# A change to a kernel

A Trainium2 kernel in Tile. Each change is traced through the code before it is run; then its result is given, and at the end why.

## The inputs

The reference program's inputs, by name, type and shape:

~~~text
x: float32 [4, 512, 256]
ctx_2048: float32 [4, 1024, 512]
mask_S_fk1: float32 [512]
mask_S_fk0: float32 [512]
L0_xattn_Wq: float32 [256, 1024]
L0_xattn_Wk: float32 [512, 1024]
L0_xattn_Wv: float32 [512, 1024]
L0_xattn_Wo: float32 [1024, 256]
L0_xattn_bo: float32 [256]
L0_xattn_token_indices_A: int32 [2]
L0_xattn_token_indices_B: int32 [2]
L1_xattn_wq: float32 [256, 256]
L1_xattn_wk: float32 [512, 64]
L1_xattn_wv: float32 [512, 64]
L1_xattn_wo: float32 [256, 256]
L1_xattn_norm_w: float32 [256]
L2_xattn_Wq: float32 [256, 1024]
L2_xattn_Wk: float32 [512, 1024]
L2_xattn_Wv: float32 [512, 1024]
L2_xattn_Wo: float32 [1024, 256]
L2_xattn_bo: float32 [256]
L2_xattn_token_indices_A: int32 [2]
L2_xattn_token_indices_B: int32 [2]
L3_xattn_Wq: float32 [256, 1024]
L3_xattn_Wk: float32 [512, 1024]
L3_xattn_Wv: float32 [512, 1024]
L3_xattn_Wo: float32 [1024, 256]
L3_xattn_bo: float32 [256]
L3_xattn_token_indices_A: int32 [2]
L3_xattn_token_indices_B: int32 [2]
~~~

## The kernel

This version passes the check below.

~~~python
from contextlib import ExitStack
import concourse.bass as bass
import concourse.tile as tile
from concourse import mybir
from concourse.masks import make_identity
from concourse._compat import with_exitstack
FP = mybir.dt.float32
BF = mybir.dt.bfloat16
I32 = mybir.dt.int32
AF = mybir.ActivationFunctionType
ALU = mybir.AluOpType
AX = mybir.AxisListType
PSUM = bass.MemoryType.PSUM
P = 128
B, S, C = 4, 512, 256
T, CT = 1024, 512
NI = S // P
NT = T // P
KC = C // P
KT = CT // P
EPS = 1e-5
SUPPRESS = 20.0
class Group:
    def __init__(self, **kw):
        self.__dict__.update(kw)
        self.masked = self.l != 1
        self.rows = [slice(64 * j, 64 * (j + 1)) for j in range(2)]
        self.name = f"{self.l}_{self.b}_{self.u}"
def units(b):
    out = []
    for l in range(4):
        for u in range(8):
            out.append(
                Group(l=l, b=b, u=u, p=u, r=u // 2, h=u % 2, first=u == 0, last=u == 7)
            )
    return out
TURNS = (
    "0000000011000010101010110000000011000001010101010100101011111100"
    "1101010101010101011011111001010101001100010100111111110011111111"
)
def order():
    streams = [units(0) + units(2), units(1) + units(3)]
    return [streams[int(s)].pop(0) for s in TURNS]
@with_exitstack
def kernel_body(ctx: ExitStack, tc: tile.TileContext, a: dict, out: bass.AP):
    nc = tc.nc
    def pool(name, **kw):
        return ctx.enter_context(tc.tile_pool(name=name, bufs=1, **kw))
    sb = pool("sb")
    ps = pool("ps", space=PSUM)
    def t_(shape, tag, name, bufs=1, dtype=FP):
        return sb.tile(shape, dtype, tag=tag, name=name, bufs=bufs)
    ps_all = ps.tile([P, 4, 1024], FP, tag="ps", name="ps")
    places = [0, 1, 2, 3]
    class Place:
        def __init__(self):
            self.n = places.pop(0)
            self.ap = ps_all[:, self.n, :]
        def back(self):
            places.append(self.n)
    st_all = t_([P, 2, NT + 1, 2 * S], "st", "st")
    def st_slot(n):
        return st_all[:, n // (NT + 1), n % (NT + 1), :]
    ctx.enter_context(tc.manual_schedule())
    ident = t_([P, P], "ident", "ident")
    make_identity(nc, ident)
    ones = t_([P, P], "ones", "ones")
    nc.vector.memset(ones, 1.0)
    eps = t_([P, 1], "eps", "eps")
    nc.vector.memset(eps, EPS)
    sel = t_([P, 4, 32], "sel", "sel")
    nc.vector.tensor_copy(
        sel, ident.rearrange("p (g d) -> p g d", d=32)[:, :, 16:17].to_broadcast([P, 4, 32])
    )
    def one_row(j):
        t = ident[:, j : j + 1]
        return t
    part = t_([P, 5], "part", "part")
    for n in range(3):
        nc.vector.tensor_tensor(part[:, n : n + 1], one_row(n), one_row(3 + n), ALU.add)
        nc.vector.tensor_tensor(part[:, n : n + 1], part[:, n : n + 1], one_row(64 + n), ALU.add)
        nc.vector.tensor_tensor(part[:, n : n + 1], part[:, n : n + 1], one_row(67 + n), ALU.add)
    for n in range(2):
        nc.vector.reduce_sum(part[:, 3 + n : 4 + n], ident[:, 3 * n : 3 * n + 3], axis=AX.X)
        rest = t_([P, 1], "rest", f"rest{n}")
        nc.vector.reduce_sum(rest, ident[:, 64 + 3 * n : 64 + 3 * n + 3], axis=AX.X)
        nc.vector.tensor_tensor(part[:, 3 + n : 4 + n], part[:, 3 + n : 4 + n], rest, ALU.add)
    aug_q = t_([P, S], "aug_q", "aug_q", dtype=BF)
    aug_k = {}
    MASKED = (0, 2, 3)
    NX = 4 * len(MASKED)
    FAR = 4.0 * T
    rank = t_([P, NX], "rank", "rank")
    key_rows = {}
    def order_keys():
        tok_i = t_([P, NX], "tok_i", "tok_i", dtype=I32)
        for i, l in enumerate(MASKED):
            for j, n in enumerate("AB"):
                at = 4 * i + 2 * j
                (nc.sync, nc.scalar, nc.gpsimd)[i].dma_start(
                    out=tok_i[:, at : at + 2],
                    in_=a[f"L{l}_xattn_token_indices_{n}"].partition_broadcast(P),
                )
        def room(n, k=NX):
            return st_slot(17)[:, n * 256 : n * 256 + k]
        def square(n):
            return room(n, NX * NX).rearrange("p (j i) -> p j i", i=NX)
        def of_j(t):
            return t.rearrange("p (j o) -> p j o", o=1).to_broadcast([P, NX, NX])
        def of_i(t):
            return t.rearrange("p (o i) -> p o i", o=1).to_broadcast([P, NX, NX])
        tok, valid, first, far = (t_([P, NX], n, n) for n in ("tok", "valid", "first", "far"))
        pos, key = t_([P, NT], "pos", "pos"), t_([P, NT], "key", "key")
        col, some = t_([P, 1], "col", "col"), t_([P, 4], "some", "some")
        before = square(0)
        nc.gpsimd.iota(
            before, pattern=[[1, NX], [-1, NX]], base=0, channel_multiplier=0,
            allow_small_or_imprecise_dtypes=True,
        )
        nc.gpsimd.iota(
            pos, pattern=[[P, NT]], base=0, channel_multiplier=1, allow_small_or_imprecise_dtypes=True
        )
        nc.vector.tensor_copy(tok, tok_i)
        nc.vector.tensor_scalar(far, tok, 0.0, float(T), ALU.is_lt, ALU.mult)
        nc.vector.tensor_tensor(tok, tok, far, ALU.add)
        nc.vector.tensor_scalar(valid, tok, 0.0, None, ALU.is_ge)
        nc.vector.scalar_tensor_tensor(valid, tok, float(T), valid, ALU.is_lt, ALU.mult)
        same = square(1)
        nc.vector.tensor_tensor(same, of_j(tok), of_i(tok), ALU.is_equal)
        nc.vector.scalar_tensor_tensor(same, before, 0.5, same, ALU.is_gt, ALU.mult)
        nc.vector.tensor_reduce(first, same, AX.X, ALU.max)
        nc.vector.scalar_tensor_tensor(first, first, 0.5, valid, ALU.is_lt, ALU.mult)
        nc.vector.tensor_tensor(same, of_j(tok), of_i(tok), ALU.is_gt)
        nc.vector.tensor_tensor(same, same, of_i(first), ALU.mult)
        nc.vector.reduce_sum(rank, same, axis=AX.X)
        nc.vector.reduce_sum(some[:, 0:1], first, axis=AX.X)
        nc.vector.tensor_tensor(far, tok, rank, ALU.subtract)
        nc.vector.scalar_tensor_tensor(far, far, -FAR, first, ALU.add, ALU.mult)
        nc.vector.tensor_scalar(far, far, FAR, None, ALU.add)
        nc.vector.tensor_copy(col, pos[:, 0:1])
        nc.vector.tensor_scalar(pos, pos, some[:, 0:1], None, ALU.subtract)
        beyond = room(2, NT * NX).rearrange("p (t j) -> p t j", j=NX)
        nc.vector.tensor_tensor(
            beyond, pos.rearrange("p (t o) -> p t o", o=1).to_broadcast([P, NT, NX]),
            far.rearrange("p (o j) -> p o j", o=1).to_broadcast([P, NT, NX]), ALU.is_ge,
        )
        nc.vector.reduce_sum(key, beyond, axis=AX.X)
        nc.vector.tensor_tensor(key, key, pos, ALU.add)
        nc.vector.tensor_scalar(far, rank, col, None, ALU.is_equal)
        nc.vector.tensor_tensor(far, far, first, ALU.mult)
        nc.vector.tensor_tensor(far, far, tok, ALU.mult)
        nc.vector.reduce_sum(some[:, 1:2], far, axis=AX.X)
        nc.vector.tensor_scalar(some[:, 2:3], pos[:, 0:1], 0.0, None, ALU.is_ge)
        nc.vector.scalar_tensor_tensor(
            key[:, 0:1], key[:, 0:1], some[:, 2:3], some[:, 1:2], ALU.mult, ALU.add
        )
        for b in range(B):
            key_rows[b] = t_([P, NT], f"key_rows{b}", f"key_rows{b}", dtype=I32)
            nc.vector.tensor_scalar(key_rows[b], key, float(T * b), None, ALU.add)
        nc.vector.scalar_tensor_tensor(rank, rank, 1.0, valid, ALU.add, ALU.mult)
        nc.vector.tensor_scalar(rank, rank, 1.0, None, ALU.subtract)
    def load_masks():
        def st_tile(name, shape, _n=[8]):
            _n[0] += 1
            return st_slot(_n[0])[:, 0 : shape[1]]
        m = st_tile("mask", (P, S))
        nc.vector.memset(m, 0.0)
        for j in range(2):
            for n, name in enumerate(("mask_S_fk1", "mask_S_fk0")):
                nc.sync.dma_start(
                    out=m[64 * j + 3 * n : 64 * j + 3 * n + 3, :], in_=a[name].partition_broadcast(3)
                )
        nc.vector.tensor_scalar(m, m, 1.0, SUPPRESS, ALU.subtract, ALU.mult)
        total = st_tile("mask_total", (P, S))
        nc.vector.memset(total, 0.0)
        for n in range(3):
            low = st_tile(f"mask_bf{n}", (P, S)).bitcast(BF)[:, 0:S]
            nc.vector.tensor_copy(low, m)
            wide = st_tile(f"mask_wide{n}", (P, S))
            nc.vector.tensor_copy(wide, low)
            nc.vector.scalar_tensor_tensor(
                total, wide, part[:, n : n + 1], total, ALU.mult, ALU.add
            )
            if n < 2:
                nc.vector.tensor_tensor(m, m, wide, ALU.subtract)
        nc.vector.tensor_copy(aug_q, total)
    def make_keys():
        key = st_slot(15)[:, 0:P]
        nc.gpsimd.iota(
            key, pattern=[[1, P]], base=0, channel_multiplier=0, allow_small_or_imprecise_dtypes=True
        )
        for i, l in enumerate(MASKED):
            at = []
            for j in range(2):
                t = st_slot(15 + i // 2)[:, (1 + 2 * (i % 2) + j) * P : (2 + 2 * (i % 2) + j) * P]
                one, two = (rank[:, 4 * i + 2 * j + n : 4 * i + 2 * j + n + 1] for n in range(2))
                nc.vector.tensor_scalar(t, key, one, None, ALU.is_equal)
                nc.vector.scalar_tensor_tensor(t, key, two, t, ALU.is_equal, ALU.max)
                at.append(t)
            nc.vector.scalar_tensor_tensor(at[0], at[1], 0.5, at[0], ALU.is_lt, ALU.mult)
            nc.vector.tensor_scalar(at[0], at[0], part[:, 3:4], None, ALU.mult)
            aug_k[l] = t_([P, P], f"aug_k{l}", f"aug_k{l}", dtype=BF)
            nc.vector.scalar_tensor_tensor(
                aug_k[l], at[1], part[:, 4:5], at[0], ALU.mult, ALU.add
            )
    columns = {}
    def load_column(name):
        t = t_([P, KC], "col" + name, "col" + name)
        nc.sync.dma_start(out=t, in_=a[name].rearrange("(k p) -> p k", p=P))
        columns[name] = t
    xs, ctx_t = {}, {}
    def new_state(l, b):
        xs[l, b] = t_([P, KC, S], "x", f"x_{l}_{b}", bufs=5)
        return xs[l, b]
    def load_parts(b, first):
        at_slot = [-1]
        def raw_tile(name, shape):
            if not first:
                return t_(list(shape), "stage", name)
            at_slot[0] += 1
            return st_slot(at_slot[0]).rearrange("p (i c) -> p i c", i=shape[1])
        def part_x():
            raw = raw_tile(f"xraw{b}", (P, NI, C))
            nc.sync.dma_start(out=raw, in_=a["x"][b].rearrange("(i p) c -> p i c", p=P))
            def rest():
                x = new_state(0, b)
                w = Place()
                m = w.ap
                for kc in range(KC):
                    for i in range(NI):
                        nc.tensor.transpose(
                            m[:, kc * S + i * P : kc * S + (i + 1) * P],
                            raw[:, i, kc * P : (kc + 1) * P], ident,
                        )
                return lambda: (nc.scalar.copy(x, m.rearrange("p (k q) -> p k q", q=S)), w.back())
            return rest
        def part_ctx(n):
            if n == 0:
                ctx_t[b] = t_([P, KT, T], "ctx", f"ctx{b}", bufs=3)
            raw = raw_tile(f"craw_{b}_{n}", (P, 2, CT))
            for i in range(2):
                nc.gpsimd.indirect_dma_start(
                    out=raw[:, i, :], out_offset=None,
                    in_=a["ctx_2048"].rearrange("b t c -> (b t) c"),
                    in_offset=bass.IndirectOffsetOnAxis(
                        ap=key_rows[b][:, 2 * n + i : 2 * n + i + 1], axis=0
                    ),
                )
            def rest():
                w = Place()
                m = w.ap
                for k in range(KT):
                    for i in range(2):
                        nc.tensor.transpose(
                            m[:, (2 * k + i) * P : (2 * k + i + 1) * P],
                            raw[:, i, k * P : (k + 1) * P], ident,
                        )
                def evacuate():
                    nc.scalar.copy(
                        ctx_t[b][:, :, 2 * n * P : 2 * (n + 1) * P],
                        m.rearrange("p (k q) -> p k q", q=2 * P),
                    )
                    w.back()
                return evacuate
            return rest
        context = [lambda n=n: part_ctx(n) for n in range(4)]
        return [part_x] + context if first else context + [part_x]
    def w_tile(g, n, kk, bufs):
        return t_([P, kk, P], f"w{n}", f"w{n}_{g.name}", bufs=bufs)
    def load_k(g):
        if g.masked or g.first:
            g.wk = load_kv(g, "k")
    def load_kv(g, n):
        w = w_tile(g, n, KT, 2)
        if g.masked:
            nc.sync.dma_start(
                out=w,
                in_=a[f"L{g.l}_xattn_W{n}"][:, g.p * P : (g.p + 1) * P].rearrange("(k p) c -> p k c", p=P),
            )
        else:
            nc.gpsimd.memset(w, 0.0)
            for k in range(KT):
                nc.sync.dma_start(
                    out=w[:, k, :].rearrange("p (g d) -> p g d", d=32)[:, :, 0:16],
                    in_=a[f"L1_xattn_w{n}"][k * P : (k + 1) * P, :].rearrange("p (g d) -> p g d", d=16),
                )
        return w
    def load_qvo(g):
        if g.masked or g.first:
            g.wv = load_kv(g, "v")
        if g.masked:
            cols = slice(g.p * P, (g.p + 1) * P)
            g.wq = w_tile(g, "q", KC, 2)
            nc.sync.dma_start(
                out=g.wq, in_=a[f"L{g.l}_xattn_Wq"][:, cols].rearrange("(k p) c -> p k c", p=P)
            )
            g.wo = t_([P, C], "wo", f"wo_{g.name}", bufs=5)
            nc.sync.dma_start(out=g.wo, in_=a[f"L{g.l}_xattn_Wo"][cols, :])
        elif g.h == 0:
            g.wq = w_tile(g, "q", KC, 2)
            nc.gpsimd.memset(g.wq, 0.0)
            for k in range(KC):
                nc.sync.dma_start(
                    out=g.wq[:, k, :].rearrange("p (g d) -> p g d", d=32)[:, :, 0:16],
                    in_=a["L1_xattn_wq"][k * P : (k + 1) * P, :].rearrange(
                        "p (g r d) -> p g r d", r=4, d=16
                    )[:, :, g.r, :],
                )
        else:
            g.wo = t_([P, C], "wo", f"wo_{g.name}", bufs=5)
            nc.gpsimd.memset(g.wo, 0.0)
            for i in range(4):
                at = 64 * i + 16 * g.r
                nc.sync.dma_start(out=g.wo[32 * i : 32 * i + 16, :], in_=a["L1_xattn_wo"][at : at + 16, :])
    gq = {}
    def k_half(g, n):
        if not g.masked:
            return k_grouped(g, n)
        if n == 0:
            g.kt = t_([P, T], "kt", f"kt_{g.name}", bufs=2)
        w = Place()
        m = w.ap[:, 0:512]
        for k in range(KT):
            nc.tensor.matmul(
                m, lhsT=g.wk[:, k, :], rhs=ctx_t[g.b][:, k, n * 512 : (n + 1) * 512],
                start=(k == 0), stop=(k == KT - 1),
            )
        return lambda: (nc.scalar.copy(g.kt[:, n * 512 : (n + 1) * 512], m), w.back())
    def k_grouped(g, h):
        if h == 0:
            g.kts = [t_([P, T // 2], f"kt1{i}", f"kt1{i}_{g.name}") for i in range(2)]
            g.kt = g.kts[0]
        w = Place()
        m = w.ap[:, 0:512]
        for k in range(KT):
            for odd in range(2):
                nc.tensor.matmul(
                    m[64 * odd : 64 * (odd + 1), :], lhsT=g.wk[:, k, 64 * h : 64 * (h + 1)],
                    rhs=ctx_t[g.b][:, k, :].rearrange("p (i e q) -> p e i q", e=2, q=P)[:, odd],
                    start=(k == 0), stop=(k == KT - 1),
                )
        return lambda: (nc.scalar.copy(g.kts[h], m), w.back())
    def v_half(g, n):
        if n == 0:
            g.v = t_([P, NT, P], "v" if g.masked else "v1", f"v_{g.name}", bufs=2 if g.masked else 1)
        w = Place()
        m = w.ap[:, 0:512]
        for t in range(4):
            for k in range(KT):
                nc.tensor.matmul(
                    m[:, t * P : (t + 1) * P],
                    lhsT=ctx_t[g.b][:, k, (4 * n + t) * P : (4 * n + t + 1) * P], rhs=g.wv[:, k, :],
                    start=(k == 0), stop=(k == KT - 1),
                )
        def evacuate():
            nc.scalar.copy(g.v[:, 4 * n : 4 * n + 4, :], m.rearrange("p (t q) -> p t q", q=P))
            w.back()
            if not g.masked:
                v = g.v.rearrange("p t (g d) -> p t g d", d=32)
                nc.vector.memset(v[:, 4 * n : 4 * n + 4, :, 16:17], 1.0)
        return evacuate
    def project_q(g):
        if g.masked:
            g.qt = t_([P, S], "qt", f"qt_{g.name}", bufs=2)
        else:
            g.qts = [t_([P, S], f"qt1{i}", f"qt1{i}_{g.name}") for i in range(2)]
            g.qt = g.qts[0]
        x = xs[g.l, g.b] if g.masked else gq[g.b, "xn"]
        w = Place()
        m = w.ap[:, 0:S]
        for k in range(KC):
            nc.tensor.matmul(m, lhsT=g.wq[:, k, :], rhs=x[:, k, :], start=(k == 0), stop=(k == KC - 1))
        def evacuate():
            if g.masked:
                nc.scalar.mul(g.qt, m, 0.125)
            else:
                for h in range(2):
                    here, there = (slice(64 * i, 64 * (i + 1)) for i in (h, 1 - h))
                    nc.scalar.mul(g.qts[h][here, :], m[here, :], 0.25)
                    nc.sync.dma_start(out=g.qts[h][there, :], in_=g.qts[h][here, :])
            w.back()
        return evacuate
    def reciprocal_rows(out_, in_, room):
        turned = room[:, 0:S]
        short = t_([P, S // 32, 1], "short", f"short{len(turns)}")
        turns.append(0)
        nc.vector.transpose(turned, in_)
        nc.vector.reciprocal(short, turned.rearrange("p (c r) -> p c r", r=32)[:, :, 0:1])
        nc.vector.transpose(
            out_.rearrange("p (c r) -> p c r", r=32), short.to_broadcast([P, S // 32, 32])
        )
    turns = []
    def norm_square(b):
        gq[b, "xn"] = t_([P, KC, S], "xn", f"xn{b}")
        nc.scalar.activation(gq[b, "xn"], xs[1, b], AF.Square)
    def rms_norm(b, room):
        x, xn, nw = xs[1, b], gq[b, "xn"], columns["L1_xattn_norm_w"]
        w = Place()
        m = w.ap[:, 0:S]
        for k in range(KC):
            nc.tensor.matmul(m, lhsT=ones, rhs=xn[:, k, :], start=(k == 0), stop=(k == KC - 1))
        def evacuate():
            inv = t_([P, S], "stage", f"inv{b}")
            nc.scalar.activation(inv, m, AF.Sqrt, bias=eps, scale=1.0 / C)
            w.back()
            reciprocal_rows(inv, inv, room)
            for k in range(KC):
                nc.vector.scalar_tensor_tensor(
                    xn[:, k, :], x[:, k, :], nw[:, k : k + 1], inv, ALU.mult, ALU.mult
                )
        return evacuate
    def scores_grouped(g, between):
        for i in range(NT // 2):
            ws = [Place(), Place()]
            for odd in range(2):
                for j in range(2):
                    rows = slice(64 * odd + 32 * j, 64 * odd + 32 * (j + 1))
                    nc.tensor.matmul(
                        ws[odd].ap[:, j * S : (j + 1) * S], lhsT=g.kt[rows, i * P : (i + 1) * P],
                        rhs=g.qt[rows, :], start=True, stop=True,
                    )
            for odd in range(2):
                keep_logits(g, 2 * i + odd, ws[odd])
            if between:
                between.pop(0)()
    def keep_logits(g, t, w):
        nc.scalar.copy(g.st[t], w.ap)
        w.back()
        if t:
            nc.vector.tensor_tensor(g.mx, g.st[0] if t == 1 else g.mx, g.st[t], ALU.max)
    def scores(g, between):
        g.st = [st_slot((NT + 1) * g.ring + t) for t in range(NT)]
        g.mx = st_slot((NT + 1) * g.ring + NT)
        if not g.masked:
            return scores_grouped(g, between)
        for t in range(NT):
            w = Place()
            m = w.ap
            keys = slice(t * P, (t + 1) * P)
            for j in range(2):
                nc.tensor.matmul(
                    m[:, j * S : (j + 1) * S], lhsT=g.kt[g.rows[j], keys], rhs=g.qt[g.rows[j], :],
                    start=True, stop=t > 0,
                )
            if t == 0:
                for j in range(2):
                    nc.tensor.matmul(
                        m[:, j * S : (j + 1) * S], lhsT=aug_k[g.l][g.rows[j], keys],
                        rhs=aug_q[g.rows[j], :], start=False, stop=True,
                    )
            keep_logits(g, t, w)
    def attend(g, blocks=range(NT)):
        if blocks[0] == 0:
            g.place = Place()
            g.po, g.psum = g.place.ap[:, 0:S], g.place.ap[:, S : 2 * S]
        for t in blocks:
            for j in range(2):
                rows = g.rows[j]
                if not g.masked:
                    rows = slice(64 * g.h + 32 * j, 64 * g.h + 32 * (j + 1))
                at, first, last = rows, 0, NT - 1
                if not g.masked:
                    at = slice(64 * (t % 2) + 32 * j, 64 * (t % 2) + 32 * (j + 1))
                    first, last = t % 2, NT - 2 + t % 2
                nc.tensor.matmul(
                    g.po[at, :], lhsT=g.v[:, t, rows], rhs=g.st[t][:, j * S : (j + 1) * S],
                    start=(t == first), stop=(t == last),
                )
    def keep_out(g):
        if g.h == 0:
            gq[g.b, "o"] = t_([P, S], "o1", f"o1_{g.name}")
        half = gq[g.b, "o"][64 * g.h : 64 * (g.h + 1), :]
        nc.scalar.copy(half, g.po[0:64, :])
        nc.vector.tensor_tensor(half, half, g.po[64:128, :], ALU.add)
        if g.h == 0:
            g.place.back()
    def sums(g):
        if g.masked:
            for j in range(2):
                nc.tensor.matmul(
                    g.psum[g.rows[j], :], lhsT=ones[:, 0:64], rhs=g.acc[:, j * S : (j + 1) * S],
                    start=True, stop=True,
                )
        else:
            nc.tensor.matmul(
                g.psum, lhsT=sel.rearrange("p g d -> p (g d)"), rhs=gq[g.b, "o"], start=True, stop=True
            )
    def max_rows(g):
        g.mcol = t_([P, 2 * NI], "mcol", f"mcol_{g.name}", bufs=2)
        w = Place()
        m = w.ap
        for n in range(2 * NI):
            nc.tensor.transpose(m[:, n * P : (n + 1) * P], g.mx[:, n * P : (n + 1) * P], ident)
        nc.vector.tensor_reduce(g.mcol, m.rearrange("p (n k) -> p n k", k=P), AX.X, ALU.max)
        w.back()
    def max_rows_turned(g):
        g.mcol = t_([P, 2 * NI], "mcol", f"mcol_{g.name}", bufs=2)
        quarter = t_([P, 32], "quarter", f"quarter_{g.name}")
        half = t_([64, 32], "half", f"half_{g.name}")
        nc.vector.tensor_reduce(
            quarter, g.mx.rearrange("p (b x) -> p b x", x=32), AX.X, ALU.max, apply_transpose=True
        )
        nc.vector.tensor_tensor(half, quarter[0:64, :], quarter[64:128, :], ALU.max)
        of = half.rearrange("x (c h) -> x h c", h=4)
        for h in range(4):
            nc.vector.tensor_tensor(
                g.mcol[32 * h : 32 * (h + 1), :], of[0:32, h, :], of[32:64, h, :], ALU.max
            )
    def max_everywhere(g):
        g.mb_place = Place()
        g.mb = g.mb_place.ap
        for n in range(2 * NI):
            nc.tensor.transpose(
                g.mb[:, n * P : (n + 1) * P], g.mcol[:, n : n + 1].to_broadcast([P, P]), ident
            )
    def exponentials(g, t):
        st = g.st[t]
        nc.vector.tensor_tensor(st, st, g.mb, ALU.subtract)
        if t == NT - 1:
            g.mb_place.back()
        nc.scalar.activation(st, st, AF.Exp)
        if not g.masked or t == 0:
            return
        g.acc = g.mx
        if t < g.now:
            running_sum(g, t)
    def attend_last(g):
        g.place = Place()
        g.po, g.psum = g.place.ap[:, 0:S], g.place.ap[:, S : 2 * S]
        parts_of = [g.st[t] for t in range(g.now, NT)] + [g.acc]
        def add(n):
            for j in range(2):
                nc.tensor.matmul(
                    g.psum[g.rows[j], :], lhsT=ones[:, 0:64], rhs=parts_of[n][:, j * S : (j + 1) * S],
                    start=(n == 0), stop=(n == NT - g.now),
                )
        for t in range(NT):
            for j in range(2):
                nc.tensor.matmul(
                    g.po[g.rows[j], :], lhsT=g.v[:, t, g.rows[j]], rhs=g.st[t][:, j * S : (j + 1) * S],
                    start=(t == 0), stop=(t == NT - 1),
                )
            if t >= g.now:
                add(t - g.now)
        add(NT - g.now)
    def running_sum(g, t):
        nc.gpsimd.tensor_tensor(g.acc, g.st[0] if t == 1 else g.acc, g.st[t], ALU.add)
    def rest_of_sum(g, behind):
        if g.now < NT:
            gate = t_([P, 1], "gate", f"gate_{g.name}")
            nc.gpsimd.tensor_copy(gate, behind.mx[:, 0:1])
        for t in range(g.now, NT):
            running_sum(g, t)
    def normalise(g):
        if not g.masked and g.h == 0:
            return
        g.ot = t_([P, S], "ot", f"ot_{g.name}")
        reciprocal_rows(g.ot, g.psum, g.mx)
        nc.vector.tensor_tensor(g.ot, g.po if g.masked else gq[g.b, "o"], g.ot, ALU.mult)
        g.place.back()
    def project_out(g):
        if not g.masked and g.h == 0:
            return
        x, acc = xs[g.l, g.b], xs.get((g.l + 1, g.b))
        opens = acc is None
        if opens:
            acc = new_state(g.l + 1, g.b)
        w = Place()
        m = w.ap
        for k in range(KC):
            nc.tensor.matmul(
                m[:, k * S : (k + 1) * S], lhsT=g.wo[:, k * P : (k + 1) * P], rhs=g.ot,
                start=True, stop=True,
            )
        y = m.rearrange("p (k q) -> p k q", q=S)
        if opens and g.masked:
            bo = columns[f"L{g.l}_xattn_bo"]
            for k in range(KC):
                nc.vector.scalar_tensor_tensor(
                    acc[:, k, :], y[:, k, :], bo[:, k : k + 1], x[:, k, :], ALU.add, ALU.add
                )
        else:
            nc.vector.tensor_tensor(acc, y, x if opens else acc, ALU.add)
        w.back()
    def store(b):
        x = xs[4, b]
        o = t_([P, NI, C], "stage", f"out{b}")
        w = Place()
        m = w.ap
        for i in range(NI):
            for k in range(KC):
                nc.tensor.transpose(
                    m[:, i * C + k * P : i * C + (k + 1) * P], x[:, k, i * P : (i + 1) * P], ident
                )
        nc.scalar.copy(o, m.rearrange("p (i c) -> p i c", c=C))
        w.back()
        nc.sync.dma_start(out=out[b].rearrange("(i p) c -> p i c", p=P), in_=o)
    groups = order()
    place = {(g.l, g.b, g.u): n for n, g in enumerate(groups) if g is not None}
    def at(n):
        return groups[n] if 0 <= n < len(groups) else None
    def share(g):
        if not g.masked and not g.first:
            head = groups[place[1, g.b, 0]]
            g.kt, g.v = head.kts[g.h], head.v
            if g.h == 1:
                g.qt = groups[place[1, g.b, g.u - 1]].qts[1]
    parts = {}
    for b in range(B):
        first = place[0, b, 0]
        for n, part_of in enumerate(load_parts(b, first == 0)):
            parts.setdefault(-3 if first == 0 else first - 7 + n, []).append(part_of)
    for n in range(-3, len(groups) + 3):
        g, g1, g2 = at(n), at(n - 1), at(n - 2)
        soon, next_ = at(n + 2), at(n + 1)
        rests = []
        def start_parts():
            rests.extend(p() for p in parts.get(n, ()))
        if n > -3:
            start_parts()
        if n == -3:
            order_keys()
            start_parts()
            load_k(at(0))
            load_qvo(at(0))
            load_k(at(1))
            load_masks()
            make_keys()
            g0 = at(0)
            items = list(rests)
            items[1:1] = [lambda: project_q(g0)]
            items[4:4] = [lambda: k_half(g0, 0)]
            for w in items + [lambda: k_half(g0, 1)]:
                w()()
        if n == 0:
            for l in (0, 2, 3):
                load_column(f"L{l}_xattn_bo")
            load_column("L1_xattn_norm_w")
        if n < 0:
            if n == -1:
                load_k(at(2))
                load_qvo(at(1))
            continue
        def load_weights():
            if at(n + 3):
                load_k(at(n + 3))
            if soon:
                load_qvo(soon)
        if n > 0:
            load_weights()
        kk, vv, qq, norm, last = [], [], [], [], []
        if soon and (soon.masked or soon.first):
            kk = [(3.4, lambda h=h: k_half(soon, h)) for h in range(2)]
        if next_ and (next_.masked or next_.first):
            vv = [(3.6, lambda h=h: v_half(next_, h)) for h in range(2)]
        if next_ and (next_.masked or next_.h == 0):
            qq = [(1.7, lambda: project_q(next_))]
        if next_ and not next_.masked and next_.first:
            norm = [(1.7, lambda: rms_norm(next_.b, st_slot((NT + 1) * ((n - 1) % 2) + NT)))]
        raw = [(1.0, rest) for rest in rests]
        if n == 0:
            kk = [(3.4, lambda h=h: k_half(next_, h)) for h in range(2)] + kk
        has_y = g2 and (g2.masked or g2.h == 1)
        late_sum = g and g1 and g1.masked and g1.now < NT
        between, cover, behind, after = [], [], [], []
        if n == 0:
            cover = [(3.6, lambda h=h: v_half(g, h)) for h in range(2)]
        if g1 and g1.masked:
            if late_sum:
                between = [lambda t=t: attend(g1, range(t, t + 1)) for t in range(3)]
                cover = [(2.6, lambda: attend(g1, range(3, 6 if not has_y else NT)))]
                if not has_y:
                    behind = [(1.7, lambda: attend(g1, range(6, NT)))]
            else:
                cover = [(6.9, lambda: attend(g1) if g else attend_last(g1))]
            if g:
                (vv if late_sum and len(vv) == 2 else behind).insert(
                    1 if late_sum and len(vv) == 2 else 0, (0.9, lambda: sums(g1))
                )
        elif g1:
            cover = [(3.5, lambda: (attend(g1), lambda: keep_out(g1))[1])] + (kk or vv)[:1]
            kk, vv = (kk[1:], vv) if kk else (kk, vv[1:])
            if g1.h == 1:
                if has_y:
                    last = [(0.4, lambda: sums(g1))]
                else:
                    behind = [(0.9, lambda: sums(g1))]
        if has_y:
            behind.append((1.7, lambda: project_out(g2)))
        if norm:
            after = after + kk + vv[:-1] + norm + raw + vv[-1:] + last + qq
        else:
            after = qq + after + kk + raw + vv + last
        def run(items):
            for _, w in items:
                done = w()
                if callable(done):
                    done()
        if g:
            g.ring = n % 2
            g.now = 4 if not next_ else NT if next_.masked else 5
            share(g)
            scores(g, between)
            if g1 and g1.masked:
                rest_of_sum(g1, g)
        run(cover)
        if g:
            turned = g.masked and g1 and g1.masked and has_y
            (max_rows_turned if turned else max_rows)(g)
        run(behind)
        if norm:
            norm_square(next_.b)
        if g:
            max_everywhere(g)
        events = [(0.4 + 1.13 * t, lambda t=t: exponentials(g, t)) for t in range(NT)] if g else []
        now = 0.0
        for us, w in after:
            done = w()
            now += us
            if callable(done):
                while events and events[0][0] < now:
                    events.pop(0)[1]()
                done()
        for _, e in events:
            e()
        if g1:
            normalise(g1)
        if n == 0:
            load_weights()
        if g2 and g2.l == 3 and g2.last:
            store(g2.b)
def kernel(**inputs):
    import numpy as _np
    import concourse.bacc as _bacc
    import concourse.tile as _tile
    from concourse import mybir as _mybir
    from concourse.bass_utils import run_bass_kernel_spmd as _run
    nc = _bacc.Bacc("TRN2", target_bir_lowering=False, num_devices=1)
    arrays, args = {}, {}
    for name, value in inputs.items():
        v = _np.ascontiguousarray(value)
        arrays[f"in_{name}_dram"] = v
        args[name] = nc.dram_tensor(
            f"in_{name}_dram", v.shape, _mybir.dt.from_np(v.dtype), kind="ExternalInput"
        ).ap()
    out = nc.dram_tensor("out_0_dram", (B, S, C), _mybir.dt.float32, kind="ExternalOutput").ap()
    with _tile.TileContext(nc) as tc:
        kernel_body(tc, args, out)
    r = _run(nc, [arrays], core_ids=[0])
    return r.results[0]["out_0_dram"]
~~~

## The check

Each version is built for the chip and then run in the instruction-level simulator with its race detector on. The run must end, and the outputs must be finite and agree with the reference within bounds. A version can fail by a data race, a semaphore race, a deadlock, NaN or inf, wrong values, a read of memory that it has not written, or a refusal by the build. The simulator fills memory that was never written with NaN and refuses most reads of bytes that still belong to an earlier tile. Tile gives a tile its slot at its first write; tiles of one tag take their slots in the order in which the code first writes them, while other ready work may be reordered; a deadlock over slots is found when the kernel is built.

## Change 1, to the kernel above

~~~diff
--- before.py
+++ after.py
@@ -72,6 +72,11 @@
     nc.vector.tensor_copy(
         sel, ident.rearrange("p (g d) -> p g d", d=32)[:, :, 16:17].to_broadcast([P, 4, 32])
     )
+    row16 = t_([P, 2], "row16", "row16")
+    nc.vector.reduce_sum(
+        row16[:, 0:1], ident.rearrange("p (g d) -> p g d", d=32)[:, :, 16], axis=AX.X
+    )
+    nc.vector.tensor_scalar(row16[:, 1:2], row16[:, 0:1], -1.0, None, ALU.mult)
     def one_row(j):
         t = ident[:, j : j + 1]
         return t
@@ -339,19 +344,30 @@
                     rhs=ctx_t[g.b][:, k, :].rearrange("p (i e q) -> p e i q", e=2, q=P)[:, odd],
                     start=(k == 0), stop=(k == KT - 1),
                 )
-        return lambda: (nc.scalar.copy(g.kts[h], m), w.back())
+        return lambda: (
+            nc.scalar.activation(g.kts[h], m, AF.Identity, bias=row16[:, 0:1]), w.back()
+        )
     def v_half(g, n):
+        v_begin(g, n)
+        return v_end(g, n)
+    def v_begin(g, n):
         if n == 0:
             g.v = t_([P, NT, P], "v" if g.masked else "v1", f"v_{g.name}", bufs=2 if g.masked else 1)
-        w = Place()
-        m = w.ap[:, 0:512]
-        for t in range(4):
+        g.v_place = Place()
+        v_quarter(g, n, 0)
+    def v_quarter(g, n, half):
+        m = g.v_place.ap[:, 0:512]
+        for t in range(2 * half, 2 * half + 2):
             for k in range(KT):
                 nc.tensor.matmul(
                     m[:, t * P : (t + 1) * P],
                     lhsT=ctx_t[g.b][:, k, (4 * n + t) * P : (4 * n + t + 1) * P], rhs=g.wv[:, k, :],
                     start=(k == 0), stop=(k == KT - 1),
                 )
+    def v_end(g, n):
+        v_quarter(g, n, 1)
+        w = g.v_place
+        m = w.ap[:, 0:512]
         def evacuate():
             nc.scalar.copy(g.v[:, 4 * n : 4 * n + 4, :], m.rearrange("p (t q) -> p t q", q=P))
             w.back()
@@ -411,18 +427,41 @@
         return evacuate
     def scores_grouped(g, between):
         for i in range(NT // 2):
-            ws = [Place(), Place()]
-            for odd in range(2):
-                for j in range(2):
-                    rows = slice(64 * odd + 32 * j, 64 * odd + 32 * (j + 1))
-                    nc.tensor.matmul(
-                        ws[odd].ap[:, j * S : (j + 1) * S], lhsT=g.kt[rows, i * P : (i + 1) * P],
-                        rhs=g.qt[rows, :], start=True, stop=True,
-                    )
-            for odd in range(2):
-                keep_logits(g, 2 * i + odd, ws[odd])
             if between:
                 between.pop(0)()
+            for odd, w in enumerate(logits_pair(g, i)):
+                if i == 0 and odd == 0:
+                    nc.scalar.copy(g.mx, w.ap)
+                else:
+                    nc.vector.tensor_tensor(g.mx, g.mx, w.ap, ALU.max)
+                w.back()
+    def logits_pair(g, i):
+        ws = [Place(), Place()]
+        for odd in range(2):
+            for j in range(2):
+                rows = slice(64 * odd + 32 * j, 64 * odd + 32 * (j + 1))
+                nc.tensor.matmul(
+                    ws[odd].ap[:, j * S : (j + 1) * S], lhsT=g.kt[rows, i * P : (i + 1) * P],
+                    rhs=g.qt[rows, :], start=True, stop=True,
+                )
+        return ws
+    def lower_queries(g):
+        w = Place()
+        m = w.ap[:, 0:S]
+        for n in range(NI):
+            for c in range(4):
+                column = NI * (c % 2) + n
+                nc.tensor.matmul(
+                    m[32 * c : 32 * (c + 1), n * P : (n + 1) * P],
+                    lhsT=g.mcol[:, column : column + 1].to_broadcast([P, 32]), rhs=ident,
+                    start=True, stop=True,
+                )
+        nc.vector.scalar_tensor_tensor(g.qt, m, row16[:, 1:2], g.qt, ALU.mult, ALU.add)
+        w.back()
+    def exponentials_pair(g, i):
+        for odd, w in enumerate(logits_pair(g, i)):
+            nc.scalar.activation(g.st[2 * i + odd], w.ap, AF.Exp)
+            w.back()
     def keep_logits(g, t, w):
         nc.scalar.copy(g.st[t], w.ap)
         w.back()
@@ -519,7 +558,7 @@
         if t == NT - 1:
             g.mb_place.back()
         nc.scalar.activation(st, st, AF.Exp)
-        if not g.masked or t == 0:
+        if t == 0:
             return
         g.acc = g.mx
         if t < g.now:
@@ -545,12 +584,6 @@
         add(NT - g.now)
     def running_sum(g, t):
         nc.gpsimd.tensor_tensor(g.acc, g.st[0] if t == 1 else g.acc, g.st[t], ALU.add)
-    def rest_of_sum(g, behind):
-        if g.now < NT:
-            gate = t_([P, 1], "gate", f"gate_{g.name}")
-            nc.gpsimd.tensor_copy(gate, behind.mx[:, 0:1])
-        for t in range(g.now, NT):
-            running_sum(g, t)
     def normalise(g):
         if not g.masked and g.h == 0:
             return
@@ -661,27 +694,28 @@
         if n == 0:
             kk = [(3.4, lambda h=h: k_half(next_, h)) for h in range(2)] + kk
         has_y = g2 and (g2.masked or g2.h == 1)
-        late_sum = g and g1 and g1.masked and g1.now < NT
         between, cover, behind, after = [], [], [], []
         if n == 0:
             cover = [(3.6, lambda h=h: v_half(g, h)) for h in range(2)]
+        grouped = g and not g.masked
+        if grouped:
+            vv = [
+                (1.8, lambda h=h, of=of: of(next_, h)) for h in range(len(vv)) for of in (v_begin, v_end)
+            ]
         if g1 and g1.masked:
-            if late_sum:
-                between = [lambda t=t: attend(g1, range(t, t + 1)) for t in range(3)]
-                cover = [(2.6, lambda: attend(g1, range(3, 6 if not has_y else NT)))]
-                if not has_y:
-                    behind = [(1.7, lambda: attend(g1, range(6, NT)))]
+            if grouped:
+                between = [lambda t=t: attend(g1, range(t, t + 2)) for t in range(0, NT, 2)]
             else:
                 cover = [(6.9, lambda: attend(g1) if g else attend_last(g1))]
             if g:
-                (vv if late_sum and len(vv) == 2 else behind).insert(
-                    1 if late_sum and len(vv) == 2 else 0, (0.9, lambda: sums(g1))
-                )
+                behind = [(0.9, lambda: sums(g1))]
         elif g1:
-            cover = [(3.5, lambda: (attend(g1), lambda: keep_out(g1))[1])] + (kk or vv)[:1]
-            kk, vv = (kk[1:], vv) if kk else (kk, vv[1:])
+            cover = [(3.5, lambda: (attend(g1), lambda: keep_out(g1))[1])]
+            if not grouped:
+                cover = cover + (kk or vv)[:1]
+                kk, vv = (kk[1:], vv) if kk else (kk, vv[1:])
             if g1.h == 1:
-                if has_y:
+                if has_y and not grouped:
                     last = [(0.4, lambda: sums(g1))]
                 else:
                     behind = [(0.9, lambda: sums(g1))]
@@ -698,11 +732,9 @@
                     done()
         if g:
             g.ring = n % 2
-            g.now = 4 if not next_ else NT if next_.masked else 5
+            g.now = NT if next_ else 4
             share(g)
             scores(g, between)
-            if g1 and g1.masked:
-                rest_of_sum(g1, g)
         run(cover)
         if g:
             turned = g.masked and g1 and g1.masked and has_y
@@ -710,9 +742,25 @@
         run(behind)
         if norm:
             norm_square(next_.b)
-        if g:
+        events = []
+        if grouped:
+            lower_queries(g)
+            if g1:
+                normalise(g1)
+            pairs = [(1.5 + 2.2 * i, lambda i=i: exponentials_pair(g, i)) for i in range(NT // 2)]
+            items, after, now = [i for i in after if next_.masked or i not in qq], [], 0.0
+            for us, w in items:
+                while pairs and pairs[0][0] <= now:
+                    after.append((0.9, pairs.pop(0)[1]))
+                    now += 0.9
+                after.append((us, w))
+                now += us
+            after.extend((0.9, pair) for _, pair in pairs)
+            if not next_.masked:
+                after.extend(qq)
+        elif g:
             max_everywhere(g)
-        events = [(0.4 + 1.13 * t, lambda t=t: exponentials(g, t)) for t in range(NT)] if g else []
+            events = [(0.4 + 1.13 * t, lambda t=t: exponentials(g, t)) for t in range(NT)]
         now = 0.0
         for us, w in after:
             done = w()
@@ -723,7 +771,7 @@
                 done()
         for _, e in events:
             e()
-        if g1:
+        if g1 and not grouped:
             normalise(g1)
         if n == 0:
             load_weights()
~~~

### Trace

1. The hunks in order.
 - `row16` [P,2] is a new tag.
 - `k_grouped` evacuates by an Identity activation with bias `row16[:, 0:1]`.
 - `v_half` splits into `v_begin`, `v_quarter` and `v_end`, holding `g.v_place`.
 - `scores_grouped` keeps only `g.mx`. `logits_pair`, `lower_queries` and `exponentials_pair` are new.
 - `exponentials` drops its masked test, and `rest_of_sum` with tag `gate` goes.
 - The scheduling of `between`, `cover`, `behind` and `vv` changes, as does `g.now`.
 - A grouped step interleaves logit pairs with `after`, moves `normalise(g1)` ahead of them and, where `next_` is not masked, puts `qq` last.

2. `row16`. `ident` viewed (g d) at d=16 is [P,4], and its X sum is 1 on partitions 16, 48, 80 and 112. Column 1 is the negative. Both are written before any reader. Each is a [P,1] fp32 scalar, legal for ScalarE and VectorE.

3. Algebra of the shift. `load_kv` clears the grouped weight and fills d<16, so PSUM row 16 of each 32-block is 0 and the bias makes `kts` 1 there. `wq` is cleared too, so `qt` row 16 is 0 and the first-pass logits are unchanged. `lower_queries` then adds `m * -row16`, so row 16 becomes -max and the second pass gives q·k - max. The ones column at `16:17` of `v` is independent of this. The values match.

4. Does `lower_queries` place the right maximum? `max_rows` puts mx columns n*128.. into mcol column n, and head j owns 4j..4j+3. For c=0, n=0 the column is 0; for c=1, n=2 it is 6; for c=3, n=3 it is 7. Partitions 32c equal 64*odd+32*j with j=c%2, as in `rows`. The product of lhsT [128,32] and ident gives mcol[n] on all 32 partitions. Sixteen writes cover all 128x512 words. Each is a one-matmul group, so clearing written-bits of a quadrant, which leaves data alone by the Trainium skill's PSUM page, loses no sum. Contraction is over all 128 rows, so only column tiles differ, and these may share a bank. The vector op has one PSUM input.

5. Row tiles in `logits_pair`. Row blocks 0, 32, 64 and 96 write ws[0] bank 0, ws[0] bank 1, ws[1] bank 0 and ws[1] bank 1: four distinct banks. Each output is 512 fp32, exactly one bank. The places come back only after their read is issued, and the tile dependencies order the next writer behind that read.

6. Can `kts`, one slot per tag, be replaced while second-pass pairs still read it? TURNS expanded gives layer 1 at positions 10..21 (b0), 32..49 (b1), 66..80 (b2) and 91..107 (b3). A new `kts` is written at first-2, that is 30, 64 and 89, while the last reads are at 21, 49 and 80. The ranges stay apart.

7. Can `qt10`/`qt11` be replaced too early? Adjacent grouped steps are 10-13 and 32-33. At n=11 (u1) next_ is u2, so `project_q(u2)` writes both tags; the items list drops qq and `after.extend(qq)` puts it behind all four pairs. At n=10 next_ has h=1, so qq is empty. At n=13 next_ is masked and qq uses tag `qt`; u4's projection comes at n=14, after u3's pairs. At n=12, u2 lowers only qts[0], and u3 takes qts[1] by `share`.

8. Places, four in all. Grouped g with masked g1: `attend` range(0,2) takes one, each pair two, so three. `max_rows` and `lower_queries` take one each beside g1's, then `normalise(g1)` returns that one. Afterwards `v_begin` holds one while a pair takes two: three. Raw and kk items return theirs within the item. With g1 of h=1 and g grouped (n=12), attend holds one until `normalise`. The list never empties.

9. `between` has ranges (0,1), (2,3), (4,5) and (6,7), popped once per i=0..3, so all eight blocks of g1 are issued before `behind` runs `sums(g1)`. Start is at t=0 and stop at t=7. `vv` becomes begin/end for h=0, then begin/end for h=1; quarters cover t=0,1 and t=2,3 and evacuation follows the second. `len(vv)` is evaluated before reassignment.

10. Removed `rest_of_sum`. For every masked g with a successor g.now=8, so `exponentials` runs sums t=1..7. The last unit has now=4: t=1..3, and `attend_last` adds st[4..7] and acc: five terms, stop at n=4. That closes the sum. The gate guarded only vector/GpSimd timing, since nothing else read it.

11. Early `normalise(g1)`. It needs `sums(g1)`: with g grouped, both masked g1 and h=1 g1 put sums in `behind`, as `last` is barred by `not grouped`. Tag `ot` has one slot, and `project_out(g2)` in `behind` reads the old one first. Its room `g1.mx` belongs to the other ring, and the acc read there is issued earlier. The trailing call is skipped by `not grouped`, so no double `back()`.

12. `g.st` of a grouped unit is now first written by `exponentials_pair`: i=0 writes st[0],st[1], i=3 writes st[6],st[7]. Can a pair be dropped? `after.extend` takes those left. The reader `attend(g1)` is in the following step. `g.mx` is first written by the copy at i=0, odd=0, then maxed seven times. An h=0 g1 passes through `normalise` at once.

13. Space is tight. The large tiles are st 73728, ctx 49152, x 20480, w 10240, wo 5120, kt 12288, v 12288, qt 8192, xn, stage, o1 and ot 12288, constants 3328: 207104 bytes, plus about 1.3 KiB of small ones, against about 208 KiB. The change adds one [P,2] tile and drops [P,1] `gate`, each one 32-byte unit, so the sum stays level.

14. Weighing: no fault was found. The riskiest new access is the late read of `g.qt` and `g.kt` by the second pass, closed by `after.extend(qq)` and by the spacing in TURNS. The version is expected to pass; what remains is an unseen builder rule on the stride-0 stationary operand of `lower_queries`.

Verdict before the run: it passes the check (chance of passing: 88 in 100).

### Result

The version passed the check. It also gave the right result on a Trainium2 chip.

## Why change 1 passed

A near version deadlocked:

~~~text
DeadlockException: Deadlock detected!
Tile qt11_1_0_2_2197 (needed by I-2202, InstActivation from kernel.py::395) is waiting for a slot of tag 'qt11' of pool 'sb' (bufs=1); all of that tag's slots are held by qt11_1_0_0_1994.
If the tiles on a line above must be live at the same time, raise bufs= for their tag or give some of them another tag.
  line 793, in kernel: with _tile.TileContext(nc) as tc:
~~~

From that version to this one:

~~~diff
--- before.py
+++ after.py
@@ -749,5 +749,5 @@
                 normalise(g1)
             pairs = [(1.5 + 2.2 * i, lambda i=i: exponentials_pair(g, i)) for i in range(NT // 2)]
-            items, after, now = after, [], 0.0
+            items, after, now = [i for i in after if next_.masked or i not in qq], [], 0.0
             for us, w in items:
                 while pairs and pairs[0][0] <= now:
@@ -757,4 +757,6 @@
                 now += us
             after.extend((0.9, pair) for _, pair in pairs)
+            if not next_.masked:
+                after.extend(qq)
         elif g:
             max_everywhere(g)
~~~

At the step of unit `u`=1 of batch 0, `g.qt` is `qts[1]` of unit 0, set in `share`. Under this change the scores are computed twice, and `exponentials_pair` calls `logits_pair`, which reads `g.qt` again after the maximum is known. The next unit in TURNS is `u`=2 with `h`=0, so `qq` holds `project_q(next_)`, which first writes new `qt10` and `qt11` tiles. Each tag has one slot.

The passing version drops `qq` from `items` with `if next_.masked or i not in qq`, and adds it behind the last pair with `after.extend(qq)`. Every read of the old query tile then precedes the new tile's first write.

The near version had `items = after`. `qq` stands first there and the first pair is due at 1.5, so the projection came before all four pairs. The message fits: `qt11_1_0_2_2197`, needed by an `InstActivation` (likely the `nc.scalar.mul` into `g.qts[h]`), waits for the slot held by `qt11_1_0_0_1994`. That tile is still to be read by pairs written later. The rule comes from the message and the stated check: a tile of a tag gets its slot at its first write, in code order. When `next_` is masked the projection writes tag `qt`, so it may stay early.

The trace in hindsight. The forecast was right. Step 7 decided it: it picks out the step where `u2` follows `u1` and closes it with `after.extend(qq)`, which is the line the near version lacked.

One false statement, in step 7: "Adjacent grouped steps are 10-13 and 32-33". TURNS also puts batch 3's units 4 and 5 at 100 and 101. It does no harm, since unit 5 has `h`=1 and `qq` is empty at 100; step 11 to 12 is the only grouped pair whose second unit has `h`=0.

The positions in step 6, the slots in step 8 and the 207104 bytes in step 13 recount correctly. The result settles the doubt in step 14 about the stride-0 stationary operand, for the build and for the chip.

To carry over. Under `tc.manual_schedule()`, when a change makes a step read a single-slot tile again later, find every place where the next unit first writes a tile of that tag, and check that it stands in the code behind the last of the new reads, including reads through a shared handle such as `g.qt`.
